# A change to a kernel

A Trainium2 kernel in raw Bass. Each change is traced through the code before it is run; then its result is given, and at the end why.

## The inputs

From the reference program:

~~~python
kernel_name = 'mk_decoder_postln_d1_seqx_r8_4095b5'
~~~

The reference program's inputs, by name, type and shape:

~~~text
x: float32 [64, 128, 128]
ctx_1024: float32 [64, 120, 128]
L0_attn_Wq: float32 [128, 128]
L0_attn_bq: float32 [128]
L0_attn_Wk: float32 [128, 128]
L0_attn_bk: float32 [128]
L0_attn_Wv: float32 [128, 128]
L0_attn_bv: float32 [128]
L0_attn_Wo: float32 [128, 128]
L0_attn_bo: float32 [128]
L0_xattn_ln_m_g: float32 [128]
L0_xattn_ln_m_b: float32 [128]
L0_xattn_ln_l_g: float32 [128]
L0_xattn_ln_l_b: float32 [128]
L0_xattn_Wq: float32 [128, 1024]
L0_xattn_Wkv: float32 [128, 2048]
L0_xattn_Wout: float32 [1024, 128]
L0_ffn_gate_w: float32 [8, 128]
L0_ffn_w_gate: float32 [8, 128, 176]
L0_ffn_w_up: float32 [8, 128, 176]
L0_ffn_w_down: float32 [8, 176, 128]
L0_ffn_sw_gate: float32 [128, 352]
L0_ffn_sw_up: float32 [128, 352]
L0_ffn_sw_down: float32 [352, 128]
~~~

## The kernel

This version passes the check below. Parts that the changes do not touch are left out, as marked.

~~~python
from contextlib import ExitStack
import concourse.bass as bass
from concourse import mybir
F32 = mybir.dt.float32
F32R = mybir.dt.float32r
ALU = mybir.AluOpType
ACT = mybir.ActivationFunctionType
AX = mybir.AxisListType.X
P = 128
EXPERTS = 8
B = 64
S = 128
D = 128
C = 120
H = 16
EPS = 1e-5
def wait(engine, semaphore, count):
    if not isinstance(count, int) or count > 0:
        engine.wait_ge(semaphore, count)
def wait_apart(engine, opened, *waits):
    waits = [(semaphore, count if isinstance(count, int) else engine.to_reg(count)) for semaphore, count in waits]
    engine.wait_ge(opened, 1)
    for semaphore, count in waits:
        wait(engine, semaphore, count)
def pipelined(engine, step, count=B, head=4, tail=4):
# ... lines 26 to 32 left out
def there(s, count=B):
    return not isinstance(s, int) or 0 <= s < count
def landed(s, parity):
    return (s - parity) * 8 + 16
class Room:
    def __init__(self, nc, stack, tag):
        self.nc, self.stack, self.tag = nc, stack, tag
    def sbuf(self, name, shape, dtype=F32):
        return self.stack.enter_context(self.nc.sbuf_tensor(f"{self.tag}_{name}", shape, dtype))
    def psum(self, name, shape):
        return self.stack.enter_context(self.nc.psum_tensor(f"{self.tag}_{name}", shape, F32))
    def sem(self, name):
        return self.stack.enter_context(self.nc.semaphore(f"{self.tag}_{name}"))
def constants(nc, ident, tri):
    with ExitStack() as stack:
        room = Room(nc, stack, "const")
# ... lines 49 to 52 left out
        def _(pool):
            nc.gpsimd.memset(ident[:], 0.0).then_inc(filled, 1)
            nc.gpsimd.memset(tri[:], 1.0).then_inc(filled, 1)
# ... lines 56 to 61 left out
class LaterWeights:
    def __init__(self, nc, stack, gains, w_q, w_kv, w_out, gate_w, w_gate, w_up, w_down, sw_gate, sw_up, sw_down):
        room = Room(nc, stack, "w")
        I = w_q.shape[1]
        F, FS = w_gate.shape[2], sw_gate.shape[1]
        FE = EXPERTS * F
        FA = FE + FS
# ... lines 69 to 75 left out
        self.rows = room.sbuf("rows", [P, 2, FA])
# ... lines 77 to 84 left out
    def load(self, sp):
        gains, w_q, w_kv, w_out, gate_w, w_gate, w_up, w_down, sw_gate, sw_up, sw_down = self.sources
        sp.dma_start(self.wq[:], w_q).then_inc(self.attention_loaded, 16)
        sp.dma_start(self.wkv[:], w_kv).then_inc(self.attention_loaded, 16)
        sp.dma_start(self.wo[:], w_out.rearrange("(j p) d -> p j d", p=P)).then_inc(self.attention_loaded, 16)
        for n, g in enumerate(gains):
            sp.dma_start(self.gain[:, n:n + 1], g.rearrange("(d o) -> d o", o=1)).then_inc(self.gains_loaded, 16)
        sp.dma_start(self.gw_rows[:], gate_w).then_inc(self.gate_loaded, 16)
        for n, (w, sw) in enumerate(((w_gate, sw_gate), (w_up, sw_up))):
            sp.dma_start(self.rows[:, n, 0:self.FE].rearrange("p (e f) -> p e f", f=self.F),
                         w.rearrange("e d f -> d e f")).then_inc(self.mlps_loaded, 16)
            sp.dma_start(self.rows[:, n, self.FE:self.FA], sw).then_inc(self.mlps_loaded, 16)
        full, at = self.FS // P, self.expert_blocks
        sp.dma_start(self.down[:, 0:at, :], w_down.rearrange("e f d -> (e f) d").rearrange("(n p) d -> p n d", p=P)
                     ).then_inc(self.down_loaded, 16)
        sp.dma_start(self.down[:, at:at + full, :], sw_down[0:full * P].rearrange("(n p) d -> p n d", p=P)
# ... lines 101 to 107 stand in the diff
    PAIRS = B // 2
    with ExitStack() as stack:
# ... lines 110 to 125 stand in the diff
        numden = room.sbuf("numden", [P, 2, NE, H])
# ... lines 127 to 167 stand in the diff
        def here(s):
            return there(s, PAIRS)
        def rows_of(dram, s, rows):
            return dram[bass.ds(s * 2, 2), rows, :].rearrange("b s d -> s b d")
        @block.sync
        def _(sp):
# ... lines 174 to 218 stand in the diff
                        k_u = qk[:, 1 - par, u, D:QK].rearrange("p (h d) -> p h d", h=H)
                        v_u = v[:, 1 - par, u].rearrange("p (h e) -> p e h", h=H)
                        nc.gpsimd.tensor_tensor(kv[:, u], k_u.unsqueeze(1).broadcast_to([P, E, H, E]),
                                                v_u.unsqueeze(3).broadcast_to([P, E, H, E]), ALU.mult
                                                ).then_inc(kv_ready, 1)
# ... lines 224 to 284 stand in the diff
                        dve.wait_ge(cum_psum, s2 * 2 + u + 1)
                        q_u = qk[:, par, u, 0:D].rearrange("p (o f) -> p o f", o=1).broadcast_to([P, E, D])
                        nc.vector.tensor_tensor(prod[:, u, 0:E].rearrange("p e h d -> p e (h d)"),
                                                ps_cum[:, u, :].rearrange("p (e f) -> p e f", e=E), q_u, ALU.mult
                                                ).then_inc(cum_taken, 1)
# ... lines 290 to 312 stand in the diff
                    wait(dve, x1_ready, (s3 - 1) * 2)
# ... lines 314 to 357 stand in the diff
            pe.wait_ge(w_loaded, 64)
            for n in range(4):
# ... lines 360 to 365 stand in the diff
                    wait(pe, turned_ready, t)
                if here(t):
                    pe.wait_ge(x_loaded[par], landed(t, par))
                    for u in range(2):
                        last = nc.tensor.transpose(ps_t[:, u * S:(u + 1) * S], x_rows[:, par, u, :], ident[:])
                if here(s3):
                    pe.wait_ge(att_ready, s3 + 1)
                    for u in range(2):
                        last = nc.tensor.transpose(ps_t[:, (2 + u) * S:(3 + u) * S],
                                                   att[:, u].rearrange("p h e -> p (h e)"), ident[:])
                if there(t, STEPS):
# ... lines 377 to 386 stand in the diff
                    pe.wait_ge(sum_ready, s3)
                if here(t):
                    for u in range(2):
                        last = nc.tensor.matmul(ps_vy[:, u * D:(u + 1) * D], turned[:, u, :], w[:, QK:3 * D],
                                                start=True, stop=True)
                if here(s3):
# ... lines 393 to 395 left out
                if there(t, STEPS):
                    last.then_inc(vy_psum, 1)
                if here(s1):
                    pe.wait_ge(qk_ready, s1 + 1)
                    wait(pe, den_taken, s1)
                    nc.tensor.matmul(ps_den[:, 0:2 * D], tri[:], qk[:, 1 - par, :, D:QK], start=True, stop=True
                                     ).then_inc(den_psum, 1)
                    for u in range(2):
                        pe.wait_ge(kv_ready, s1 * 2 + u + 1)
                        wait(pe, cum_taken, s1 * 2 - 1 + u)
                        flat = kv[:, u].rearrange("p e h d -> p (e h d)")
                        for n in range(2):
                            last = nc.tensor.matmul(ps_cum[:, u, n * 512:(n + 1) * 512], tri[:],
                                                    flat[:, n * 512:(n + 1) * 512], start=True, stop=True)
                        last.then_inc(cum_psum, 1)
            pipelined(pe, step, PAIRS, 4, 4)
def split_product(nc, out, stationary, moving, first=True, last=True):
# ... lines 413 to 419 stand in the diff
    KT = K // 2
    PAIRS = H // 2
    UNITS = 2 * PAIRS
    ROUNDS = B // 2
    with ExitStack() as stack:
        room = Room(nc, stack, "x")
# ... lines 426 to 430 left out
        nk = room.sbuf("nk", [KT, 2, 2, 2, D])
# ... lines 432 to 439 left out
        probT = room.sbuf("probT", [KT, 2, 2, 2, S])
        outT = room.sbuf("outT", [P, 2, 2, PAIRS // 2, S])
        hsum = room.sbuf("hsum", [P, 2, D])
        stat = room.sbuf("stat", [P, 2, 6])
# ... lines 444 to 450 stand in the diff
        ps_O = room.psum("ps_O", [P, 2, 512])
        ps_G = room.psum("ps_G", [P, 512])
# ... lines 453 to 459 stand in the diff
        kT_psum, kT_ready = room.sem("kT_psum"), room.sem("kT_ready")
        kT_hi_ready, kT_lo_ready = room.sem("kT_hi_ready"), room.sem("kT_lo_ready")
        G_psum, G_hi_ready, G_lo_ready = room.sem("G_psum"), room.sem("G_hi_ready"), room.sem("G_lo_ready")
# ... lines 463 to 467 left out
        sum_ready, stat_ready, mom_ready = room.sem("sum_ready"), room.sem("stat_ready"), room.sem("mom_ready")
        half_ready, vare_ready, rstd_ready = room.sem("half_ready"), room.sem("vare_ready"), room.sem("rstd_ready")
        xnew_ready, x2_ready = room.sem("xnew_ready"), room.sem("x2_ready")
        block = stack.enter_context(nc.Block())
        def rounds(engine, body):
            with engine.Fori(0, ROUNDS // 2) as i:
                for parity in range(2):
# ... lines 475 to 492 stand in the diff
            pool.wait_ge(half_ready, 1)
            pool.sem_inc(x2_ready, 2)
            def split_keys(n, par):
                wait_apart(pool, half_ready, (kT_ready, n + 1))
                nc.gpsimd.tensor_copy(kT_part[0][:, par], kT_full[:]).then_inc(kT_hi_ready, 1)
# ... lines 498 to 509 stand in the diff
                wait_apart(pool, half_ready, (xnew_ready, n + 1))
# ... lines 511 to 519 stand in the diff
            for k in range(2):
                pool.wait_ge(ones_ready, k + 1)
                nc.gpsimd.affine_select(out=view, in_=view, compare_op=ALU.not_equal, fill=1.0, base=-k * EXPERTS,
                                        pattern=[[-1, EXPERTS], [0, later.F]], channel_multiplier=1
                                        ).then_inc(ones_ready, 1)
            pool.wait_ge(ones_ready, 3)
            nc.gpsimd.tensor_copy(later.spread[:], built).then_inc(spread_ready, 1)
            pool.wait_ge(later.mlps_loaded, 64)
            for n, part in enumerate((later.gate_part, later.up_part)):
                nc.gpsimd.tensor_copy(part[0][:], later.rows[:, n, :]).then_inc(part_ready, 1)
# ... lines 530 to 536 left out
        def _(act):
            for n in range(4):
                act.wait_ge(wT_psum, n + 1)
                dst = (wqT, wkT)[n // 2]
                nc.scalar.copy(dst[:, n % 2 * 4:n % 2 * 4 + 4, :], ps_S[:, n % 2, :]).then_inc(wT_ready, 1)
# ... lines 542 to 545 left out
            act.wait_ge(later.attention_loaded, 48)
            nc.scalar.copy(wv_part[0][:], wkv[:, I:2 * I]).then_inc(wv_hi_ready, 1)
            def G_hi(n, pair):
                act.wait_ge(G_psum, n + 1)
                nc.scalar.copy(G_part[0][:, pair], ps_G[:]).then_inc(G_hi_ready, 1)
            def V_copy(n, hf, u, tile):
                act.wait_ge(V_psum, n + 1)
                nc.scalar.copy(V[:, hf, u, tile, :], ps_V[0:KT, :]).then_inc(V_ready, 1)
            def exponentials(n, k):
                act.wait_ge(max_ready, n + 1)
                for h in range(2):
                    nc.scalar.activation(prob[:, k, h, :], ps_S[:, k, h * K:(h + 1) * K], ACT.Exp,
                                         bias=nmax[:, k, h:h + 1], accum_out=total[:, k, h:h + 1]).then_inc(exp_ready, 1)
            def out_copy(u, hf, n):
                act.wait_ge(O_psum, n + 1)
                nc.scalar.copy(outT[:, u, hf], ps_O[:, u, :]).then_inc(outT_ready, 1)
            def body(r, par):
                unit = r * UNITS
                for s in range(UNITS):
                    act.wait_ge(T_psum, unit + s + 1)
                    nc.scalar.copy(probT[:, s % 2], ps_T[0:KT, s % 2, :]).then_inc(probT_ready, 1)
# ... lines 567 to 585 left out
        def _(dve):
# ... lines 587 to 592 left out
            dve.wait_ge(wv_hi_ready, 1)
            nc.vector.tensor_tensor(wv_part[1][:], wkv[:, I:2 * I], wv_part[0][:].bitcast(F32), ALU.subtract
                                    ).then_inc(wv_lo_ready, 1)
            dve.wait_ge(later.gains_loaded, 64)
            def keys(n):
                dve.wait_ge(kT_psum, n + 1)
                wait(dve, kT_lo_ready, n)
                rows = ps_V[:, 0:2 * K].rearrange("p (u k) -> p u k", u=2)
# ... lines 601 to 606 stand in the diff
                                        G_part[0][:, pair].bitcast(F32).rearrange("p h u q -> p (h u q)"), ALU.subtract
                                        ).then_inc(G_lo_ready, 1)
            def maxima(n, k):
# ... lines 610 to 619 left out
            def residual(r):
                dve.wait_ge(y_psum, r + 1)
                dve.wait_ge(x2_ready, r * 2 + 2)
                nc.vector.tensor_tensor(hsum[:].rearrange("p u d -> p (u d)"), ps_G[:, 0:2 * D],
                                        X[:, bass.ds(r * 2 * D, 2 * D)], ALU.add).then_inc(sum_ready, 1)
                dve.wait_ge(sum_ready, r + 2)
                for u in range(2):
                    nc.vector.bn_stats(stat[:, u, :], hsum[:, u, :]).then_inc(stat_ready, 1)
                for u in range(2):
                    wait_apart(dve, wv_hi_ready, (stat_ready, r * 2 + u + 1))
                    nc.vector.bn_aggr(mom[:, u, :], stat[:, u, :]).then_inc(mom_ready, 1)
            def body(r, par):
                unit = r * UNITS
                for s in range(UNITS):
                    if s:
                        normal(unit + s + 1, (s + 1) % 2)
# ... lines 636 to 646 stand in the diff
            dve.sem_inc(sum_ready, 1)
            for k in range(2):
                maxima(k, k)
# ... lines 650 to 653 left out
        def _(pe):
            pe.wait_ge(later.attention_loaded, 48)
# ... lines 656 to 671 left out
                                            wkT[odd:odd + DH, jj, :], start=True, stop=True)
                last.then_inc(M_psum, 1)
# ... lines 674 to 680 stand in the diff
                        last = nc.tensor.transpose(ps_V[:, at:at + KT], nk[:, par, u, tile, :], ident[0:KT, 0:KT])
                last.then_inc(kT_psum, 1)
            def make_G(pair, keys_par, j):
                for h in range(2):
                    last = split_product(nc, ps_G[:, h * 256:(h + 1) * 256], [m[:, 2 * j + h, :] for m in M_part],
                                         [k[:, keys_par, :, C:K] for k in kT_part])
# ... lines 687 to 700 left out
            def body(r, par):
                unit = r * UNITS
                for s in range(UNITS):
# ... lines 704 to 712 left out
                    if u == 0:
                        pe.wait_ge(G_lo_ready, r * PAIRS + ahead + 1)
# ... lines 715 to 718 left out
                    if u == 0:
                        if s == 0:
                            pe.wait_ge(sum_ready, r + 1)
# ... lines 722 to 743 left out
                pe.wait_ge(G_lo_ready, r * PAIRS + 10)
# ... lines 745 to 763 left out
GROUP = 4
# ... lines 765 to 767 left out
def experts(nc, X, ident, later, out):
    FE, FA = later.FE, later.FA
    NB = later.blocks
    NE = later.expert_blocks
    TOP = -16.0
    ROUTE_AT = 8
    STEPS = 21
# ... lines 775 to 777 left out
    rows_of = [min(P, FA - n * P) for n in range(NB)]
    with ExitStack() as stack:
        room = Room(nc, stack, "e")
# ... lines 781 to 787 left out
        shifted, score, rest, equal, order, first, second, both, picked = (
# ... lines 789 to 791 left out
        c_rows = room.sbuf("c_rows", [P, GROUP, 2 * EXPERTS], F32R)
# ... lines 793 to 799 left out
        stat = room.sbuf("stat", [P, GROUP, 6])
        mom = room.sbuf("mom", [P, GROUP, 2])
        vare = room.sbuf("vare", [P, GROUP])
        rstd = room.sbuf("rstd", [P, GROUP])
        half = room.sbuf("half", [P, GROUP])
# ... lines 805 to 811 left out
        half_ready = room.sem("half_ready")
# ... lines 813 to 822 left out
        sum_ready, stat_ready, mom_ready = room.sem("sum_ready"), room.sem("stat_ready"), room.sem("mom_ready")
        vare_ready, rstd_ready, result_ready = room.sem("vare_ready"), room.sem("rstd_ready"), room.sem("result_ready")
# ... lines 825 to 828 left out
        def here(s):
            return there(s, GROUPS)
# ... lines 831 to 842 left out
        def _(pool):
# ... lines 844 to 848 left out
            def hidden_lo(s, n):
                rows = rows_of[n]
# ... lines 851 to 873 left out
        def _(act):
# ... lines 875 to 881 left out
            def hidden_hi(s, n):
                rows = rows_of[n]
# ... lines 884 to 917 left out
        def _(dve):
# ... lines 919 to 955 left out
            def step(t, par):
                s1, s2 = t - 1, t - 2
                for n in range(NB):
# ... lines 959 to 961 left out
                    if here(s1):
                        rows = rows_of[n]
# ... lines 964 to 967 left out
                        first = act_up if n < NE else hidden
# ... lines 969 to 999 left out
                    if ROUTE_AT <= n and here(t):
                        blocks = NB - ROUTE_AT
                        if n == ROUTE_AT:
                            dve.wait_ge(score_ready, t + 1)
                            wait(dve, c_psum, t)
                        first_k, end_k = ((n + i - ROUTE_AT) * len(routing) // blocks for i in range(2))
                        for k in range(first_k, end_k):
                            back, operation = routing[k]
                            dve.wait_ge(routed, t * STEPS + k + 2 - back)
# ... lines 1009 to 1011 left out
        def _(pe):
            pe.wait_ge(later.gate_loaded, 16)
            nc.tensor.transpose(ps_m[:, 0:EXPERTS], later.gw_rows[:], ident[0:EXPERTS, 0:EXPERTS]).then_inc(gw_psum, 1)
            pe.wait_ge(gw_lo_ready, 1)
            pe.wait_ge(down_lo_ready, 2)
            def project_down(s, n):
                rows = rows_of[n]
# ... lines 1019 to 1023 left out
            def spread_weights(s, n, par):
                pe.wait_ge(cT_ready, s + 1)
                wait(pe, scaled_ready, s * NE + n - 1 if n else s * NE)
                nc.tensor.matmul(ps_c[:, n % 2, :], spread[:, n * P:(n + 1) * P], cT[:, par, :], start=True, stop=True
                                 ).then_inc(spread_psum, 1)
            def step(t, par):
                s1, s2 = t - 1, t - 2
                for n in range(NB):
                    if here(s1):
                        rows = rows_of[n]
                        xT = [x[:, 1 - par, :] for x in xT_part]
                        wait(pe, silu_ready, s1 * NB + n - 1)
# ... lines 1036 to 1039 left out
                        wait(pe, act_ready, s1 * NB + n - 1)
# ... lines 1041 to 1044 left out
                    if n == 0 and here(s1):
                        pe.wait_ge(routed, (s1 + 1) * STEPS)
# ... lines 1047 to 1052 left out
                    if n == LAG and here(s1):
                        wait(pe, yT_ready, s1)
                    if n >= LAG and here(s1):
                        project_down(s1, n - LAG)
                    if n == LAG and here(s2):
                        pe.wait_ge(yT_ready, s2 + 1)
                        wait(pe, lo_ready, s2 + 3 if not isinstance(s2, int) else min(s2 + 3, GROUPS))
# ... lines 1060 to 1062 left out
                    if n == 1 and here(t):
                        pe.wait_ge(x_ready, t + 1)
                        wait(pe, cT_ready, t)
# ... lines 1066 to 1068 left out
                    if n == 4 and here(t):
                        pe.wait_ge(lo_ready, t + 1)
                        wait(pe, sum_ready, t - 1)
                        split_product(nc, ps_m[0:EXPERTS, :], [g[:] for g in gw_part], [x[:, par, :] for x in xT_part]
                                      ).then_inc(logitT_psum, 1)
                    if n == 5 and here(t):
                        wait_apart(pe, down_lo_ready, (logitT_ready, t + 1))
                        for k in range(GROUP):
                            last = nc.tensor.transpose(ps_m[:, k * EXPERTS:(k + 1) * EXPERTS],
                                                       logitT[:, k * S:(k + 1) * S], ident[0:EXPERTS, 0:EXPERTS])
                        last.then_inc(logit_psum, 1)
# ... lines 1080 to 1086 stand in the diff
        tri = stack.enter_context(nc.sbuf_tensor("tri", [P, P], F32))
# ... lines 1088 to 1095 stand in the diff
          "L0_xattn_Wq", "L0_xattn_Wkv", "L0_xattn_Wout", "L0_ffn_gate_w", "L0_ffn_w_gate", "L0_ffn_w_up",
          "L0_ffn_w_down", "L0_ffn_sw_gate", "L0_ffn_sw_up", "L0_ffn_sw_down"]
def kernel(**inputs):
# ... lines 1099 to 1111 left out
~~~

## The check

Each version is built for the chip and then run in the instruction-level simulator with its race detector on. The run must end, and the outputs must be finite and agree with the reference within bounds. A version can fail by a data race, a semaphore race, a deadlock, NaN or inf, wrong values, a read of memory that it has not written, or a refusal by the build. The simulator fills memory that was never written with NaN and refuses most reads of bytes that still belong to an earlier tile.

## Change 1, to the kernel above

~~~diff
--- before.py
+++ after.py
@@ -101,7 +101,7 @@
                      ).then_inc(self.down_loaded, 16)
         sp.dma_start(self.down[0:self.FS - full * P, at + full, :], sw_down[full * P:self.FS]
                      ).then_inc(self.down_loaded, 16)
-def linear_attention(nc, X, nkv, ident, tri, x, ctx, weights, biases, later):
+def linear_attention(nc, X, lat, ident, tri, x, weights, biases, later):
     E = D // H
     NE = E + 1
     QK = 2 * D
@@ -110,16 +110,18 @@
         room = Room(nc, stack, "lin")
         w_rows = room.sbuf("w_rows", [P, 4, D])
         w = room.sbuf("w", [P, 4 * D])
-        b_qkv = room.sbuf("b_qkv", [P, 3 * D])
+        b_qk = room.sbuf("b_qk", [1, QK])
+        b_qk_part = [room.sbuf(f"b_qk_{n}", [1, QK], F32R) for n in ("hi", "lo")]
+        b_v = room.sbuf("b_v", [P, D])
+        ones = room.sbuf("ones", [1, P], F32R)
         b_o = room.sbuf("b_o", [P, D])
         x_rows = room.sbuf("x_rows", [P, 2, 2, D])
-        c_rows = room.sbuf("c_rows", [C, 2, 2, D])
         turned = room.sbuf("turned", [P, 4, S])
-        z = room.sbuf("z", [P, 2, 2, QK])
+        pos = room.sbuf("pos", [P, 2, 2 * QK])
         v = room.sbuf("v", [P, 2, 2, D])
-        mag = room.sbuf("mag", [P, 2, QK])
-        dec = room.sbuf("dec", [P, 2, QK])
-        log = room.sbuf("log", [P, 2, QK])
+        mag = room.sbuf("mag", [P, 2 * QK])
+        dec = room.sbuf("dec", [P, 2 * QK])
+        log = room.sbuf("log", [P, 2 * QK])
         qk = room.sbuf("qk", [P, 2, 2, QK])
         kv = room.sbuf("kv", [P, 2, E, H, E])
         prod = room.sbuf("prod", [P, 2, NE, H, E])
@@ -127,41 +129,37 @@
         inv = room.sbuf("inv", [P, 2, H])
         att = room.sbuf("att", [P, 2, H, E])
         res = room.sbuf("res", [P, 2, 2, D])
-        stat = room.sbuf("stat", [P, 4, 6])
-        mom = room.sbuf("mom", [P, 2, 4, 2])
-        square = room.sbuf("square", [P, 2, 6])
-        scale = room.sbuf("scale", [P, 2, 6])
-        shift = room.sbuf("shift", [P, 2, 6])
-        half = room.sbuf("half", [P, 6])
+        stat = room.sbuf("stat", [P, 2, 6])
+        mom = room.sbuf("mom", [P, 2, 2, 2])
+        square = room.sbuf("square", [P, 2, 4])
+        scale = room.sbuf("scale", [P, 2, 4])
+        shift = room.sbuf("shift", [P, 2, 4])
+        half = room.sbuf("half", [P, 4])
         nlat = room.sbuf("nlat", [P, 2, 2, D])
-        nctx = room.sbuf("nctx", [C, 2, 2, D])
         ps_t = room.psum("ps_t", [P, 512])
         ps_qk = room.psum("ps_qk", [P, 512])
         ps_vy = room.psum("ps_vy", [P, 512])
         ps_cum = room.psum("ps_cum", [P, 2, 1024])
         ps_den = room.psum("ps_den", [P, 512])
-        w_loaded, bqkv_loaded, bo_loaded = room.sem("w_loaded"), room.sem("bqkv_loaded"), room.sem("bo_loaded")
+        w_loaded, bqk_loaded, bvo_loaded = room.sem("w_loaded"), room.sem("bqk_loaded"), room.sem("bvo_loaded")
         res_loaded = [room.sem(f"res_loaded{n}") for n in range(4)]
         x_loaded = [room.sem(f"x_loaded{n}") for n in range(2)]
-        c_loaded = [room.sem(f"c_loaded{n}") for n in range(2)]
         lat_stored = [room.sem(f"lat_stored{n}") for n in range(2)]
-        ctx_stored = [room.sem(f"ctx_stored{n}") for n in range(2)]
         wT_psum, wT_ready = room.sem("wT_psum"), room.sem("wT_ready")
-        half_ready, mom_ready = room.sem("half_ready"), room.sem("mom_ready")
+        half_ready, ones_ready = room.sem("half_ready"), room.sem("ones_ready")
+        b_hi_ready, b_lo_ready = room.sem("b_hi_ready"), room.sem("b_lo_ready")
         t_psum, turned_ready = room.sem("t_psum"), room.sem("turned_ready")
         qk_psum, vy_psum = room.sem("qk_psum"), room.sem("vy_psum")
-        z_ready, v_ready = room.sem("z_ready"), room.sem("v_ready")
+        pos_ready, v_ready, vb_ready = room.sem("pos_ready"), room.sem("v_ready"), room.sem("vb_ready")
         mag_ready, dec_ready, log_ready = room.sem("mag_ready"), room.sem("dec_ready"), room.sem("log_ready")
         qk_ready, kv_ready = room.sem("qk_ready"), room.sem("kv_ready")
         den_psum, cum_psum = room.sem("den_psum"), room.sem("cum_psum")
         den_taken, cum_taken = room.sem("den_taken"), room.sem("cum_taken")
         numden_ready, inv_ready, att_ready = room.sem("numden_ready"), room.sem("inv_ready"), room.sem("att_ready")
         bias_added, sum_ready = room.sem("bias_added"), room.sem("sum_ready")
-        stat_ready = room.sem("stat_ready")
-        cstat_ready = room.sem("cstat_ready")
+        stat_ready, mom_ready = room.sem("stat_ready"), room.sem("mom_ready")
         square_ready, scale_ready, shift_ready = (room.sem(n) for n in ("square_ready", "scale_ready", "shift_ready"))
-        x1_ready, nlat_ready, nctx_ready = room.sem("x1_ready"), room.sem("nlat_ready"), room.sem("nctx_ready")
-        ymom_ready, cmom_ready = room.sem("ymom_ready"), room.sem("cmom_ready")
+        x1_ready, nlat_ready = room.sem("x1_ready"), room.sem("nlat_ready")
         block = stack.enter_context(nc.Block())
         QUART = B // 4
         STEPS = PAIRS + 3
@@ -174,45 +172,41 @@
             for n, weight in enumerate(weights):
                 sp.dma_start(w_rows[:, n, :], weight).then_inc(w_loaded, 16)
             def step(t, par):
-                s2, s5 = t - 2, t - 5
-                if here(s2):
-                    sp.wait_ge(nctx_ready, s2 * 2 + 2)
-                    sp.dma_start(rows_of(nkv, s2, slice(0, C)), nctx[:, par]).then_inc(ctx_stored[par], 16)
+                s5 = t - 5
                 if here(s5):
                     sp.wait_ge(nlat_ready, s5 * 2 + 2)
-                    sp.dma_start(rows_of(nkv, s5, slice(C, C + S)), nlat[:, 1 - par]).then_inc(lat_stored[1 - par], 16)
+                    sp.dma_start(rows_of(lat, s5, slice(0, S)), nlat[:, 1 - par]).then_inc(lat_stored[1 - par], 16)
                 if here(t):
                     wait(sp, t_psum, t - 1)
                     sp.dma_start(x_rows[:, par], rows_of(x, t, slice(0, S))).then_inc(x_loaded[par], 16)
-                    wait(sp, nctx_ready, t * 2 - 2)
-                    sp.dma_start(c_rows[:, par], rows_of(ctx, t, slice(0, C))).then_inc(c_loaded[par], 16)
                 if isinstance(t, int) and t == 5:
                     later.load(sp)
             pipelined(sp, step, PAIRS, 6, 6)
             for par in range(2):
                 sp.wait_ge(lat_stored[par], 16 * PAIRS // 2)
-                sp.wait_ge(ctx_stored[par], 16 * PAIRS // 2)
         @block.gpsimd
         def _(pool):
             nc.gpsimd.memset(half[:], -0.5).then_inc(half_ready, 1)
-            nc.gpsimd.memset(mom[:], 1.0).then_inc(half_ready, 1)
-            pool.wait_ge(half_ready, 2)
-            pool.wait_ge(bo_loaded, 16)
+            nc.gpsimd.memset(ones[:].bitcast(F32), 1.0).then_inc(ones_ready, 1)
+            pool.wait_ge(half_ready, 1)
+            pool.wait_ge(bvo_loaded, 32)
             for n in range(4):
                 pool.wait_ge(res_loaded[n], 16)
             def step(t, par):
-                s1 = t - 1
-                if there(s1, STEPS):
-                    pool.wait_ge(square_ready, s1 * 2 + 2)
-                    wait(pool, shift_ready, s1 * 2 - 2)
-                    wait(pool, x1_ready, (s1 - 4) * 2)
-                    nc.gpsimd.tensor_tensor(scale[:, 1 - par, :], square[:, 1 - par, :], half[:], ALU.pow
+                s1, s4 = t - 1, t - 4
+                if here(s4):
+                    pool.wait_ge(square_ready, s4 * 2 + 2)
+                    wait(pool, x1_ready, s4 * 2 - 2)
+                    nc.gpsimd.tensor_tensor(scale[:, par, :], square[:, par, :], half[:], ALU.pow
                                             ).then_inc(scale_ready, 1)
                 if here(s1):
                     pair = X[:, bass.ds(s1 * 2 * D, 2 * D)]
                     nc.gpsimd.tensor_tensor(pair.rearrange("p (b d) -> p b d", b=2), pair.rearrange("p (b d) -> p b d", b=2),
                                             b_o[:].unsqueeze(1).broadcast_to([P, 2, D]), ALU.add).then_inc(bias_added, 1)
                     pool.wait_ge(v_ready, s1 + 1)
+                    nc.gpsimd.tensor_tensor(v[:, 1 - par], v[:, 1 - par], b_v[:].unsqueeze(1).broadcast_to([P, 2, D]),
+                                            ALU.add).then_inc(vb_ready, 1)
+                    pool.wait_ge(vb_ready, s1 + 1)
                     pool.wait_ge(qk_ready, s1 + 1)
                     for u in range(2):
                         wait(pool, cum_psum, s1 * 2 - 1 + u)
@@ -224,61 +218,59 @@
             pipelined(pool, step, PAIRS, 6, 4)
         @block.scalar
         def _(act):
-            for n in range(3):
-                act.dma_start(b_qkv[:, n * D:(n + 1) * D],
-                              biases[n].rearrange("(o d) -> o d", o=1).broadcast_to([P, D])).then_inc(bqkv_loaded, 16)
-            act.dma_start(b_o[:], biases[3].rearrange("(o d) -> o d", o=1).broadcast_to([P, D])).then_inc(bo_loaded, 16)
+            for n in range(2):
+                act.dma_start(b_qk[:, n * D:(n + 1) * D], biases[n].rearrange("(o d) -> o d", o=1)
+                              ).then_inc(bqk_loaded, 16)
+            for b, n in ((b_v, 2), (b_o, 3)):
+                act.dma_start(b[:], biases[n].rearrange("(o d) -> o d", o=1).broadcast_to([P, D])
+                              ).then_inc(bvo_loaded, 16)
             for n in range(4):
                 act.dma_start(X[:, n * QUART * D:(n + 1) * QUART * D].rearrange("s (b d) -> s b d", d=D),
                               x[n * QUART:(n + 1) * QUART].rearrange("b s d -> s b d")).then_inc(res_loaded[n], 16)
             act.wait_ge(wT_psum, 1)
             nc.scalar.copy(w[:], ps_t[:]).then_inc(wT_ready, 1)
             def step(t, par):
-                s1, s3, s4 = t - 1, t - 3, t - 4
+                s3, s4 = t - 3, t - 4
                 if there(t, STEPS):
                     first, last = (0 if here(t) else 2), (4 if here(s3) else 2)
                     act.wait_ge(t_psum, t + 1)
                     nc.scalar.copy(turned[:, first:last, :], ps_t[:, first * S:last * S]).then_inc(turned_ready, 1)
-                if there(s1, STEPS):
-                    act.wait_ge(shift_ready, s1 * 2 + 2)
                 def normalise(out, rows, column, ready):
-                    height = C if column in (2, 3) else P
-                    nc.scalar.activation(out, rows, ACT.Identity, bias=shift[0:height, 1 - par, column:column + 1],
-                                         scale=scale[0:height, 1 - par, column:column + 1]).then_inc(ready, 1)
-                if here(s1):
-                    wait(act, ctx_stored[1 - par], landed(s1, 1 - par) - 16)
-                    for u in range(2):
-                        normalise(nctx[:, 1 - par, u, :], c_rows[:, 1 - par, u, :], 2 + u, nctx_ready)
+                    nc.scalar.activation(out, rows, ACT.Identity, bias=shift[:, par, column:column + 1],
+                                         scale=scale[:, par, column:column + 1]).then_inc(ready, 1)
                 if here(s4):
+                    act.wait_ge(shift_ready, s4 + 1)
                     wait(act, lat_stored[par], landed(s4, par) - 16)
                     for u in range(2):
-                        normalise(nlat[:, par, u, :], res[:, par, u, :], 4 + u, nlat_ready)
+                        normalise(nlat[:, par, u, :], res[:, par, u, :], 2 + u, nlat_ready)
                     for u in range(2):
                         normalise(X[:, bass.ds((s4 * 2 + u) * D, D)], res[:, par, u, :], u, x1_ready)
                 if here(t):
-                    act.wait_ge(z_ready, t + 1)
+                    act.wait_ge(qk_psum, t + 1)
                     wait(act, dec_ready, t)
-                    nc.scalar.activation(mag[:], z[:, par], ACT.Abs).then_inc(mag_ready, 1)
+                    nc.scalar.activation(mag[:], ps_qk[:], ACT.Abs).then_inc(mag_ready, 1)
+                    wait(act, qk_ready, t - 1)
+                    nc.scalar.activation(pos[:, par], ps_qk[:], ACT.Relu).then_inc(pos_ready, 1)
                     act.wait_ge(mag_ready, t + 1)
                     wait(act, log_ready, t)
                     nc.scalar.activation(dec[:], mag[:], ACT.Exp, scale=-1.0).then_inc(dec_ready, 1)
+                    act.wait_ge(vy_psum, t + 1)
+                    wait(act, sum_ready, s3 + 1)
+                    wait(act, kv_ready, t * 2 - 2)
+                    nc.scalar.copy(v[:, par].rearrange("p u d -> p (u d)"), ps_vy[:, 0:2 * D]).then_inc(v_ready, 1)
                     act.wait_ge(dec_ready, t + 1)
                     wait(act, qk_ready, t)
                     nc.scalar.activation(log[:], dec[:], ACT.Ln, bias=1.0).then_inc(log_ready, 1)
             pipelined(act, step, PAIRS, 4, 4)
         @block.vector
         def _(dve):
-            dve.wait_ge(bqkv_loaded, 48)
-            dve.wait_ge(half_ready, 2)
-            def stats(rows, source, first, ready):
-                for u in range(2):
-                    nc.vector.bn_stats(stat[0:rows, first + u, :], source(u)).then_inc(ready, 1)
-            def moments(rows, par, first, ready, s, done):
-                for u in range(2):
-                    wait_apart(dve, half_ready, (ready, s * 2 + u + 1))
-                    nc.vector.bn_aggr(mom[0:rows, par, first + u, :], stat[0:rows, first + u, :]).then_inc(done, 1)
+            dve.wait_ge(bqk_loaded, 32)
+            nc.vector.tensor_copy(b_qk_part[0][:], b_qk[:]).then_inc(b_hi_ready, 1)
+            dve.wait_ge(b_hi_ready, 1)
+            nc.vector.tensor_tensor(b_qk_part[1][:], b_qk[:], b_qk_part[0][:].bitcast(F32), ALU.subtract
+                                    ).then_inc(b_lo_ready, 1)
             def step(t, par):
-                s1, s2, s3 = t - 1, t - 2, t - 3
+                s1, s2, s3, s4 = t - 1, t - 2, t - 3, t - 4
                 if here(s2):
                     wait(dve, numden_ready, s2)
                     for u in range(2):
@@ -290,23 +282,18 @@
                     nc.vector.tensor_tensor(prod[:, :, E].rearrange("p u h d -> p u (h d)"),
                                             ps_den[:, 0:2 * D].rearrange("p (u f) -> p u f", u=2), qk[:, par, :, 0:D],
                                             ALU.mult).then_inc(den_taken, 1)
-                if there(s1, STEPS):
-                    dve.wait_ge(scale_ready, s1 + 1)
-                    wait(dve, x1_ready, (s1 - 4) * 2)
-                    for columns, rows in ((slice(0, 4), slice(0, 4)), (slice(4, 6), slice(0, 2))):
-                        nc.vector.scalar_tensor_tensor(shift[:, 1 - par, columns], mom[:, 1 - par, rows, 0], -1.0,
-                                                       scale[:, 1 - par, columns], ALU.mult, ALU.mult
-                                                       ).then_inc(shift_ready, 1)
+                if here(s4):
+                    dve.wait_ge(scale_ready, s4 + 1)
+                    wait(dve, x1_ready, s4 * 2 - 2)
+                    nc.vector.scalar_tensor_tensor(shift[:, par, :].rearrange("p (k u) -> p k u", k=2),
+                                                   mom[:, par, :, 0].unsqueeze(1).broadcast_to([P, 2, 2]), -1.0,
+                                                   scale[:, par, :].rearrange("p (k u) -> p k u", k=2), ALU.mult,
+                                                   ALU.mult).then_inc(shift_ready, 1)
                 if here(s1):
                     dve.wait_ge(log_ready, s1 + 1)
                     wait(dve, den_psum, s1 - 1)
-                    nc.vector.scalar_tensor_tensor(qk[:, 1 - par], z[:, 1 - par], 0.0, log[:], ALU.max, ALU.add
-                                                   ).then_inc(qk_ready, 1)
-                if here(t):
-                    dve.wait_ge(qk_psum, t + 1)
-                    nc.vector.tensor_tensor(z[:, par], ps_qk[:].rearrange("p (u f) -> p u f", u=2),
-                                            b_qkv[:, 0:QK].unsqueeze(1).broadcast_to([P, 2, QK]), ALU.add
-                                            ).then_inc(z_ready, 1)
+                    nc.vector.tensor_tensor(qk[:, 1 - par].rearrange("p u f -> p (u f)"), pos[:, 1 - par], log[:], ALU.add
+                                            ).then_inc(qk_ready, 1)
                 if here(s3):
                     dve.wait_ge(vy_psum, t + 1)
                     dve.wait_ge(bias_added, s3 + 1)
@@ -314,44 +301,33 @@
                     nc.vector.tensor_tensor(res[:, 1 - par], ps_vy[:, 2 * D:4 * D].rearrange("p (u f) -> p u f", u=2),
                                             X[:, bass.ds(s3 * 2 * D, 2 * D)].rearrange("p (u f) -> p u f", u=2), ALU.add
                                             ).then_inc(sum_ready, 1)
-                if here(t):
-                    dve.wait_ge(vy_psum, t + 1)
-                    wait(dve, kv_ready, t * 2 - 2)
-                    nc.vector.tensor_tensor(v[:, par], ps_vy[:, 0:2 * D].rearrange("p (u f) -> p u f", u=2),
-                                            b_qkv[:, QK:3 * D].unsqueeze(1).broadcast_to([P, 2, D]), ALU.add
-                                            ).then_inc(v_ready, 1)
                 if here(s3):
-                    wait_apart(dve, half_ready, (sum_ready, s3 + 1), (ymom_ready, s3 * 2))
-                    stats(P, lambda u: res[:, 1 - par, u, :], 0, stat_ready)
+                    wait_apart(dve, b_lo_ready, (sum_ready, s3 + 1), (mom_ready, s3 * 2))
+                    for u in range(2):
+                        nc.vector.bn_stats(stat[:, u, :], res[:, 1 - par, u, :]).then_inc(stat_ready, 1)
                 if here(s2):
                     dve.wait_ge(den_taken, s2 + 1)
                     wait(dve, att_ready, s2)
                     nc.vector.tensor_reduce(numden[:], prod[:], AX, ALU.add).then_inc(numden_ready, 1)
                 if here(s3):
-                    moments(P, par, 0, stat_ready, s3, ymom_ready)
-                if here(t):
-                    wait_apart(dve, half_ready, (c_loaded[par], landed(t, par)), (cmom_ready, t * 2))
-                    stats(C, lambda u: c_rows[:, par, u, :], 2, cstat_ready)
+                    for u in range(2):
+                        wait_apart(dve, b_lo_ready, (stat_ready, s3 * 2 + u + 1))
+                        nc.vector.bn_aggr(mom[:, 1 - par, u, :], stat[:, u, :]).then_inc(mom_ready, 1)
                 if here(s2):
                     dve.wait_ge(numden_ready, s2 + 1)
                     nc.vector.reciprocal(inv[:], numden[:, :, E, :]).then_inc(inv_ready, 1)
-                if here(t):
-                    moments(C, par, 2, cstat_ready, t, cmom_ready)
                 if here(s2):
                     dve.wait_ge(inv_ready, s2 + 1)
                     wait(dve, t_psum, t)
                     nc.vector.tensor_tensor(att[:].rearrange("p u h e -> p u e h"), numden[:, :, 0:E, :],
                                             inv[:].unsqueeze(2).broadcast_to([P, 2, E, H]), ALU.mult
                                             ).then_inc(att_ready, 1)
-                if there(t, STEPS):
-                    if here(s3):
-                        dve.wait_ge(ymom_ready, s3 * 2 + 2)
-                    if here(t):
-                        dve.wait_ge(cmom_ready, t * 2 + 2)
-                    nc.vector.tensor_scalar(square[:, par, 0:4], mom[:, par, :, 1], EPS, None, ALU.add
+                if here(s3):
+                    dve.wait_ge(mom_ready, s3 * 2 + 2)
+                    nc.vector.tensor_scalar(square[:, 1 - par, 0:2], mom[:, 1 - par, :, 1], EPS, None, ALU.add
                                             ).then_inc(square_ready, 1)
-                    nc.vector.tensor_scalar(square[:, par, 4:6], mom[:, par, 0:2, 1], 1.0 + EPS, EPS * EPS, ALU.mult,
-                                            ALU.add).then_inc(square_ready, 1)
+                    nc.vector.tensor_scalar(square[:, 1 - par, 2:4], mom[:, 1 - par, :, 1], 1.0 + EPS, EPS * EPS,
+                                            ALU.mult, ALU.add).then_inc(square_ready, 1)
             pipelined(dve, step, PAIRS, 6, 4)
         @block.tensor
         def _(pe):
@@ -360,6 +336,8 @@
                 last = nc.tensor.transpose(ps_t[:, n * D:(n + 1) * D], w_rows[:, n, :], ident[:])
             last.then_inc(wT_psum, 1)
             pe.wait_ge(wT_ready, 1)
+            pe.wait_ge(b_lo_ready, 1)
+            pe.wait_ge(ones_ready, 1)
             def step(t, par):
                 s1, s3 = t - 1, t - 3
                 if there(t, STEPS):
@@ -377,10 +355,12 @@
                     last.then_inc(t_psum, 1)
                     pe.wait_ge(turned_ready, t + 1)
                 if here(t):
-                    wait(pe, z_ready, t)
+                    wait(pe, pos_ready, t)
                     for u in range(2):
-                        last = nc.tensor.matmul(ps_qk[:, u * QK:(u + 1) * QK], turned[:, u, :], w[:, 0:QK],
-                                                start=True, stop=True)
+                        out = ps_qk[:, u * QK:(u + 1) * QK]
+                        nc.tensor.matmul(out, ones[:], b_qk_part[1][:], start=True, stop=False)
+                        nc.tensor.matmul(out, ones[:], b_qk_part[0][:], start=False, stop=False)
+                        last = nc.tensor.matmul(out, turned[:, u, :], w[:, 0:QK], start=False, stop=True)
                     last.then_inc(qk_psum, 1)
                     wait(pe, v_ready, t)
                 if there(s3 - 1, PAIRS):
@@ -413,7 +393,7 @@
     nc.tensor.matmul(out, stationary[0], moving[1], start=first, stop=False)
     nc.tensor.matmul(out, stationary[1], moving[0], start=False, stop=False)
     return nc.tensor.matmul(out, stationary[0], moving[0], start=False, stop=last)
-def cross_attention(nc, X, nkv, ident, later):
+def cross_attention(nc, X, lat, ctx, ident, later):
     DH = 64
     I = H * DH
     K = C + S
@@ -444,7 +424,11 @@
         mom = room.sbuf("mom", [P, 2, 2])
         vare = room.sbuf("vare", [P, 2])
         rstd = room.sbuf("rstd", [P, 2])
-        half = room.sbuf("half", [P, 1])
+        cstat = room.sbuf("cstat", [C, 2, 6])
+        cmom = room.sbuf("cmom", [C, 2, 2])
+        cvare = room.sbuf("cvare", [C, 2])
+        crstd = room.sbuf("crstd", [C, 2])
+        half = room.sbuf("half", [P, 2])
         xnew = room.sbuf("xnew", [P, 2, D])
         ps_S = room.psum("ps_S", [P, 2, 512])
         ps_T = room.psum("ps_T", [P, 2, 512])
@@ -453,7 +437,10 @@
         ps_V = room.psum("ps_V", [P, 512])
         ones_ready, spread_ready = room.sem("ones_ready"), room.sem("spread_ready")
         part_ready = room.sem("part_ready")
-        nk_loaded = [room.sem(f"nk_loaded{n}") for n in range(2)]
+        ctx_loaded = [room.sem(f"ctx_loaded{n}") for n in range(2)]
+        lat_loaded = [room.sem(f"lat_loaded{n}") for n in range(2)]
+        cstat_ready, cmom_ready, cvare_ready = room.sem("cstat_ready"), room.sem("cmom_ready"), room.sem("cvare_ready")
+        crstd_ready, ctx_ready = room.sem("crstd_ready"), room.sem("ctx_ready")
         wT_psum, wT_ready = room.sem("wT_psum"), room.sem("wT_ready")
         M_psum, M_hi_ready, M_lo_ready = room.sem("M_psum"), room.sem("M_hi_ready"), room.sem("M_lo_ready")
         wv_hi_ready, wv_lo_ready = room.sem("wv_hi_ready"), room.sem("wv_lo_ready")
@@ -475,18 +462,25 @@
                     body(i * 2 + parity, parity)
         @block.sync
         def _(sp):
-            def load(r, b, par):
-                for u in range(2):
-                    sp.dma_start(nk[:, par, u], nkv[bass.ds(b + u, 1)].rearrange("o (t k) d -> k (o t) d", t=2)
-                                 ).then_inc(nk_loaded[par], 16)
-            load(0, 0, 0)
-            load(1, 2, 1)
+            def load(b, par):
+                pair = bass.ds(b, 2)
+                sp.dma_start(nk[0:C, par, :, 0, :], ctx[pair].rearrange("b s d -> s b d")).then_inc(ctx_loaded[par], 16)
+                sp.dma_start(nk[C:KT, par, :, 0, :], lat[pair, 0:KT - C, :].rearrange("b s d -> s b d")
+                             ).then_inc(lat_loaded[par], 16)
+                sp.dma_start(nk[:, par, :, 1, :], lat[pair, KT - C:S, :].rearrange("b s d -> s b d")
+                             ).then_inc(lat_loaded[par], 16)
+            load(0, 0)
+            load(2, 1)
             with sp.Fori(1, ROUNDS // 2) as i:
                 for par in range(2):
                     sp.wait_ge(kT_psum, i * 2 + par - 1)
-                    load(i * 2 + par, i * 4 + par * 2, par)
-            sp.wait_ge(kT_psum, ROUNDS - 1)
-            load(ROUNDS, 0, 0)
+                    load(i * 4 + par * 2, par)
+            for par in range(2):
+                sp.wait_ge(kT_psum, ROUNDS - 1 + par)
+                load(par * 2, par)
+            for par in range(2):
+                sp.wait_ge(ctx_loaded[par], (ROUNDS // 2 + 1) * 16)
+                sp.wait_ge(lat_loaded[par], (ROUNDS // 2 + 1) * 32)
         @block.gpsimd
         def _(pool):
             nc.gpsimd.memset(half[:], -0.5).then_inc(half_ready, 1)
@@ -498,12 +492,22 @@
                 pool.wait_ge(kT_hi_ready, n + 1)
                 nc.gpsimd.tensor_tensor(kT_part[1][:, par], kT_full[:], kT_part[0][:, par].bitcast(F32), ALU.subtract
                                         ).then_inc(kT_lo_ready, 1)
+            def normalise_context(n, par):
+                wait_apart(pool, half_ready, (cmom_ready, n * 2 + 2))
+                nc.gpsimd.tensor_scalar(cvare[:], cmom[:, :, 1], EPS, None, ALU.add).then_inc(cvare_ready, 1)
+                pool.wait_ge(cvare_ready, n + 1)
+                nc.gpsimd.tensor_tensor(crstd[:], cvare[:], half[0:C, :], ALU.pow).then_inc(crstd_ready, 1)
+                wait_apart(pool, half_ready, (crstd_ready, n + 1))
+                for u in range(2):
+                    rows = nk[0:C, par, u, 0, :]
+                    nc.gpsimd.tensor_scalar(rows, rows, cmom[:, u, 0:1], crstd[:, u:u + 1], ALU.subtract, ALU.mult
+                                            ).then_inc(ctx_ready, 1)
             def normalise(r, u):
                 n = r * 2 + u
                 wait_apart(pool, half_ready, (mom_ready, n + 1))
                 nc.gpsimd.tensor_scalar(vare[:, u:u + 1], mom[:, u, 1:2], EPS, None, ALU.add).then_inc(vare_ready, 1)
                 pool.wait_ge(vare_ready, n + 1)
-                nc.gpsimd.tensor_tensor(rstd[:, u:u + 1], vare[:, u:u + 1], half[:], ALU.pow).then_inc(rstd_ready, 1)
+                nc.gpsimd.tensor_tensor(rstd[:, u:u + 1], vare[:, u:u + 1], half[:, 0:1], ALU.pow).then_inc(rstd_ready, 1)
                 wait_apart(pool, half_ready, (rstd_ready, n + 1))
                 nc.gpsimd.tensor_scalar(xnew[:, u, :], hsum[:, u, :], mom[:, u, 0:1], rstd[:, u:u + 1], ALU.subtract,
                                         ALU.mult).then_inc(xnew_ready, 1)
@@ -511,9 +515,12 @@
                 nc.gpsimd.tensor_copy(X[:, bass.ds(n * D, D)], xnew[:, u, :]).then_inc(x2_ready, 1)
             def body(r, par):
                 split_keys(r + 1, 1 - par)
+                normalise_context(r + 2, par)
                 normalise(r, 0)
                 normalise(r, 1)
+            normalise_context(0, 0)
             split_keys(0, 0)
+            normalise_context(1, 1)
             built = outT[:].rearrange("p u n j q -> p (u n j q)")[:, 0:later.FE]
             view = built.rearrange("p (e f) -> p e f", f=later.F)
             nc.gpsimd.memset(built, 0.0).then_inc(ones_ready, 1)
@@ -601,6 +608,13 @@
                 nc.vector.tensor_scalar(kT_full[:, :, 0:C], rows[:, :, 0:C], gain[:, 0:1], gain[:, 1:2], ALU.mult, ALU.add)
                 nc.vector.tensor_scalar(kT_full[:, :, C:K], rows[:, :, C:K], gain[:, 2:3], gain[:, 3:4], ALU.mult, ALU.add
                                         ).then_inc(kT_ready, 1)
+            def context_moments(n, par):
+                wait_apart(dve, wv_hi_ready, (ctx_loaded[par], landed(n, par)), (ctx_ready, n * 2))
+                for u in range(2):
+                    nc.vector.bn_stats(cstat[:, u, :], nk[0:C, par, u, 0, :]).then_inc(cstat_ready, 1)
+                for u in range(2):
+                    wait_apart(dve, wv_hi_ready, (cstat_ready, n * 2 + u + 1))
+                    nc.vector.bn_aggr(cmom[:, u, :], cstat[:, u, :]).then_inc(cmom_ready, 1)
             def G_lo(n, pair):
                 dve.wait_ge(G_hi_ready, n + 1)
                 nc.vector.tensor_tensor(G_part[1][:, pair].rearrange("p h u q -> p (h u q)"), ps_G[:],
@@ -636,11 +650,15 @@
                     maxima(unit + s + 2, s % 2)
                     if s == 4:
                         keys(r + 1)
+                    if s == 5:
+                        context_moments(r + 2, par)
                     if s % 2 == 0:
                         G_lo(r * PAIRS + s // 2 + 2, s // 2 % 2)
                 normal(unit + UNITS + 1, 1)
                 residual(r)
+            context_moments(0, 0)
             keys(0)
+            context_moments(1, 1)
             for j in range(2):
                 G_lo(j, j)
             dve.wait_ge(G_lo_ready, 2)
@@ -674,7 +692,8 @@
             pe.wait_ge(M_lo_ready, 4)
             pe.wait_ge(wv_lo_ready, 1)
             def keys(n, par):
-                pe.wait_ge(nk_loaded[par], (n - par) * 16 + 32)
+                pe.wait_ge(ctx_ready, n * 2 + 2)
+                pe.wait_ge(lat_loaded[par], (n - par) * 16 + 32)
                 for u in range(2):
                     for tile in range(2):
                         at = u * K + tile * KT
@@ -1080,7 +1099,7 @@
             run(pe, step)
 def decoder(nc, x, ctx, Wq, bq, Wk, bk, Wv, bv, Wo, bo, m_g, m_b, l_g, l_b, xWq, xWkv, xWout,
             gate_w, w_gate, w_up, w_down, sw_gate, sw_up, sw_down, out):
-    nkv = nc.dram_tensor("normalised_keys", (B, C + S, D), F32, kind="Internal").ap()
+    lat = nc.dram_tensor("latents", (B, S, D), F32, kind="Internal").ap()
     with ExitStack() as stack:
         X = stack.enter_context(nc.sbuf_tensor("X", [P, B * D], F32))
         ident = stack.enter_context(nc.sbuf_tensor("ident", [P, P], F32))
@@ -1088,8 +1107,8 @@
         later = LaterWeights(nc, stack, (m_g, m_b, l_g, l_b), xWq, xWkv, xWout, gate_w, w_gate, w_up, w_down, sw_gate,
                              sw_up, sw_down)
         constants(nc, ident, tri)
-        linear_attention(nc, X, nkv, ident, tri, x, ctx, (Wq, Wk, Wv, Wo), (bq, bk, bv, bo), later)
-        cross_attention(nc, X, nkv, ident, later)
+        linear_attention(nc, X, lat, ident, tri, x, (Wq, Wk, Wv, Wo), (bq, bk, bv, bo), later)
+        cross_attention(nc, X, lat, ctx, ident, later)
         experts(nc, X, ident, later, out)
 INPUTS = ["x", "ctx_1024", "L0_attn_Wq", "L0_attn_bq", "L0_attn_Wk", "L0_attn_bk", "L0_attn_Wv", "L0_attn_bv",
           "L0_attn_Wo", "L0_attn_bo", "L0_xattn_ln_m_g", "L0_xattn_ln_m_b", "L0_xattn_ln_l_g", "L0_xattn_ln_l_b",
~~~

### Trace

1. The hunks in order.
- Signature: `nkv`, `ctx` give way to `lat`.
- Linear buffers: `b_qk`, two F32R parts, `b_v`, `ones`; `c_rows`, `z`, `nctx` go; `pos` arrives; `stat`, `mom`, `square`, `scale`, `shift` shrink.
- Semaphores: `pos_ready`, `vb_ready`, `b_hi_ready`, `b_lo_ready`, `ones_ready` arrive; `z_ready`, `nctx_ready`, `cmom_ready` go.
- Sync: context loads and stores go.
- Pool: `pow` moves to s4; a bias add on `v` arrives.
- Scalar: Abs and Relu read `ps_qk`; a copy makes `v`.
- Vector: statistics at s3, shift at s4.
- Tensor: bias enters `ps_qk` by ones matmuls.
- Cross: context is loaded raw into `nk[0:C]`, normalised in place by Pool with moments from Vector.
- Decoder: `lat` is (B, S, D).

2. Space: `b_qkv` 1536 B, `c_rows` 2048, `z` 4096, `nctx` 2048 leave. `b_qk` and its parts cost 3×1024, `b_v` 512, `ones` 512, `pos` 4096. The linear part shrinks. The cross part grows by under 200 bytes. No PSUM tensor changes.

3. `ps_qk` accumulation. The u=0 group runs start to stop, then u=1 begins with `start=True` in the same bank. The Trainium skill's PSUM page says a first matmul clears bits over the bank, not data; u=0 is finished, so its sums stay. The ones matmuls have K=1, M=128, N=256, both operands F32R, and the third is F32 with `w` and `turned`. `w` and `turned` are F32 tiles declared without a dtype, as before. Mixed dtypes occur between instructions only, never inside one. `ones` is F32R, written by a `memset` through `bitcast(F32)`; 1.0 is exact in any rounding. Could the builder demand an F32R producer? `outT` and others are written as F32R by copies, while `constants` is hidden; the bitcast write is a point the printed lines do not settle. The value itself is representable.

4. Bias parts: Vector waits `bqk_loaded` 32 (two loads of 16), writes hi, waits `b_hi_ready`, writes lo. `b_qk[:, n*D:(n+1)*D]` from `biases[n]` is [1,128]. PE waits `b_lo_ready` 1 and `ones_ready` 1, so hi is covered through Vector's own wait. Lo plus hi rebuilds the bias.

5. `ps_qk` readers. Abs waits `qk_psum` t+1; Relu follows on the same engine, PE's next write waits `pos_ready` t. At t=1 that is 1, raised by Relu of pair 0. Is Abs finished by then? Scalar is strict FIFO, Relu issues after Abs; moreover PE at t=1 waits `turned_ready` 2, an Act instruction issued after Act's `mag_ready` wait at t=0. Closed. Abs and Relu are one engine, so no bank collision with another.

6. `pos` has two slots. Relu of t writes `pos[:, par]`, last read by qk of pair t-2; `wait(act, qk_ready, t - 1)` means pairs up to t-2 are done. `mag`: Abs waits `dec_ready` t. `dec` waits `log_ready` t, `log` waits `qk_ready` t. Could these cycle? At step t, Act waits `qk_ready` t, which Vector raises in its step t from `log_ready` t, raised in Act's step t-1. Vector before that in step t does s2 work needing `cum_psum` (t-2)*2+2, raised in PE's step t-1, and `scale_ready` for s4.

7. Deadlock through the `v` copy. Act at t waits `sum_ready` s3+1 = t-2, raised by Vector in its step t for pair t-3. Vector's sum needs `vy_psum` t+1, `bias_added` t-2, and `x1_ready` (t-4)*2. `x1_ready` up to pair t-5 only needs Act's step t-1. This wait keeps Act off bank `ps_vy` until Vector has read it. And Vector's read is after `vy_psum`, which PE raises after `pe.wait_ge(...)`. Closed for collision at s3 present. For t=0..2, s3+1 is ≤0, no wait and no Vector read.
PE's next write at t+1 waits `v_ready` t+1 and `sum_ready` s3 in its own step, the value of all earlier sums. For t beyond PAIRS, Act makes no copy.

8. Vector at step t before the sum: qk at s1 waits `log_ready` t, from Act step t-1. Shift at s4 waits `scale_ready` t-3, Pool step t needs `square_ready` (t-4)*2+2 = 2t-6, raised in Vector step t-1 (pair t-4 via s3). Pool's s4 branch opens Pool's step t, after Pool step t-1 whose kv needs `qk_ready` t-1 and `cum_psum`; those come from step t-1 and step t-2 work. Act step t waits `shift_ready` t-3 from Vector's step t. Vector's shift waits `x1_ready` (t-4)*2-2: written `s4 * 2 - 2`. Act raised 2*s4 in steps through t-1. Fine.

9. Slots of `scale`, `shift`, `mom`, `square`. Pair s3 writes `[1-par]`; at t+1 it is s4 with par flipped, so `[par]` there equals the same slot. Scale slot reuse: pair p overwrites p-2, read by shift p-2 and by Act's x1 of p-2. `x1_ready` 2p-2 means pairs through p-2 done (2(p-1)). Closed. `mom[p]` overwrites p-2, read by shift p-2 on Vector at step p+2; written at step p+3, one engine in order with other Vector waits between. Does the race detector need a semaphore? Vector waits `scale_ready` p and `x1_ready` 2(p-1)… at step p+3 the shift is of pair p-1, waiting `x1_ready` 2p-4; the pair-p sum waits `(s3-1)*2` = 2p-2, and Act's x1 of p-2 follows `shift_ready` p-1. Closed by that. `square[p]` rewritten: Pool's scale p-2 precedes shift p-2, same chain.

10. `shift` dims: `mom[:, par, :, 0]` is [P,2], unsqueezed to [P,1,2], broadcast [P,2,2]; scale columns k=0 for x1, k=1 for nlat. Column u and 2+u match Act. Squares: var+eps, then var(1+eps)+eps². The second normalisation of x1 has variance var/(var+eps), giving the product 1/sqrt(var + eps(var+eps)). Correct.

11. Pool on `v`: waits `v_ready` s1+1, adds `b_v` in place, then waits `vb_ready`. Pool waits `bvo_loaded` 32, two loads. Act rewrites the slot after `kv_ready` t*2-2, pairs through t-2. Closed. `half_ready` dropped to 1, one memset on that semaphore.
Also `kv` and `den` still use `qk` alone; `qk` rewrite waits `den_psum` s1-1, `prod` reads on the same Vector are covered by its own wait `den_taken` s2+1 in step t-1, and Pool's k_u reads of pair s1-2 precede `kv_ready`. PE's cum of that pair follows, and Vector took `cum_psum` in its s2 work at step t-1. Closed.

12. Remaining waits with removed names: PE `wait(pe, z_ready, t)` replaced. Vector's `res[:, 1-par]` wait on `x1_ready` covers nlat too, since x1 follows nlat on Act. Sync store reads `nlat[:, 1-par]` at s5 while Act reuses on `lat_stored`. x loads: `t_psum` t-1 still guards. `wait_apart(dve, b_lo_ready, ...)` merely needs an already passed semaphore of 1. Act's Abs is emitted with `mag_ready`, Relu with `pos_ready`. Good.

13. Cross loads. KT=124, C=120; `nk[C:KT]` partitions 120–123 by DMA, legal. K order: tile 0 is ctx 0–119 then lat 0–3, tile 1 is lat 4–127. Matches old concatenation. Lat count per load 32; two loads in flight on one slot's semaphore? Loads of one slot are separated by `kT_psum`, and PE waited the full 32 beforehand: `keys(n)`: (n-par)*16+32 = 32 for n=0, 64 for n=2. Closed. `landed(n, par)` = (n-par)*8+16: 16, 32. Closed. Increments per slot: first, 15 in the loop, one tail: 17 = ROUNDS//2+1. Final waits match.

14. Rounds 32 and 33: body(31) calls `keys(32)` and `normalise_context(33)`, `context_moments(33)`. Sync's tail loads 32 after `kT_psum` 31 and 33 after `kT_psum` 32; keys(31) is in PE's round 30, raising 32. Vector's context_moments(r+2) at s=5 comes after keys(r+1). Slot par of r+2 equals slot of r, freed at `kT_psum` r+1. Loaded before. Closed.

15. In-place hazard and order: Vector's wait carries `ctx_ready` n*2, so `cstat`, `cmom` are free. `cvare` rewrite: Pool waits `cmom_ready` after that chain, whose `ctx_ready` proves earlier reads. Pool's write to `nk` after `cmom_ready` n*2+2, all stats done since aggr waited. PE's transposes wait `ctx_ready` n*2+2. The sync DMA then waits `kT_psum`. `cmom[:, u, 0:1]` and `crstd[:, u:u+1]` are both F32.

16. Deadlock in cross: Pool body r: split_keys(r+1) needs `kT_ready`, then context r+2 needs Vector s=5 of round r, then normalise needs residual r, last on Vector. Vector at s=6, 7 needs no Pool result of the new kind; keys' `kT_lo_ready` n precedes. PE keys(r+1) needs `ctx_ready` 2r+4: contexts 0..r+1, from Pool body r-1. Pool there finishes normalise(r-1) later, after context. Closed. Startup: Vector context_moments(0), keys(0), context_moments(1), the last waiting `ctx_ready` 2; Pool context(0), split(0), context(1). Vector's keys(0) needs PE's keys(0), which needs `ctx_ready` 2. Consistent, no cycle.

17. Pool `pow` through `tensor_tensor` with `half[0:C, :]` [120,2] and `crstd` [120,2] agree. `rstd` uses `half[:, 0:1]`. The one memset of `half` covers both. DRAM `lat` is written in an earlier block whose sync waits `lat_stored` in full, 16·16 each.

18. Riskiest: Act's copy out of `ps_vy` beside Vector's residual read, closed by `wait(act, sum_ready, s3 + 1)`; next the F32R `ones` written through a bitcast. The semaphores, slots and values traced agree; the forecast is a pass, with the hidden builder rules on F32R as the remaining doubt.

Verdict before the run: it passes the check (chance of passing: 75 in 100).

### Result

The version passed the check.

## Why change 1 passed

A near version failed with a data race:

~~~text
RaceCondition: Single-core race (core 0)
WRITE(e_act_up) without proper synchronization with prior op WRITE(x_nk) that updates x_lat_loaded1 to 544, but this WRITE only waited on x_lat_loaded1 >= 512. The prior op is SDMA packets on HWDGE queue of SP (qSPDynamicHW) engines 0,1,2,3 (#184 on engine 0).
Prior Instruction I-1209 :  SP DMACopy out=[dt.float32@x_nk_set+640:[[1024, 124], [256, 2], [1, 128]]] in=[dt.float32@latents_set+33280:[[128, 124], [16384, 2], [1, 128]]] queue=qSPDynamicHW mode=Copy oob_is_err=True cce_op=AluOpType.bypass single_packet=False ant_dge_precooked=True  update:S[x_lat_loaded1]+=16
[cut]
~~~

From that version to this one:

~~~diff
--- before.py
+++ after.py
@@ -479,4 +479,7 @@
                 sp.wait_ge(kT_psum, ROUNDS - 1 + par)
                 load(par * 2, par)
+            for par in range(2):
+                sp.wait_ge(ctx_loaded[par], (ROUNDS // 2 + 1) * 16)
+                sp.wait_ge(lat_loaded[par], (ROUNDS // 2 + 1) * 32)
         @block.gpsimd
         def _(pool):
~~~

The weak place is the end of `cross_attention`: loads that nothing in the room consumes. Vector and Pool run two rounds ahead, so `context_moments(r + 2, par)` reaches 33 and sync must issue the tail `load(par * 2, par)` for both slots.

For slot 1, Vector's wait on round 33 covers the context rows: `landed(33, 1)` is 272 = 17 × 16. The latent rows have no such reader. The last odd `keys` that PE needs is 31, waiting (31 − 1) × 16 + 32 = 512, while 17 loads of 32 bring `lat_loaded[1]` to 544.

The message shows those numbers: `x_lat_loaded1` goes to 544, and the later write of `e_act_up` has waited only for 512. Its prior DMA is the tail one: `x_nk_set+640` is slot 1, tile 1, and `latents_set+33280` is batch 2, row 4. `experts` reuses those bytes.

`sp.wait_ge(lat_loaded[par], (ROUNDS // 2 + 1) * 32)` waits for 544 before sync leaves the block. The deciding rule comes from the message, and the Trainium skill's DMA page agrees: only the full count means that the data has landed. The passing kernel had one tail load, `load(ROUNDS, 0, 0)`, on slot 0, and no odd one.

On a chip. No chip run of this version is shown, and a pass in the simulator leaves that open.

The trace in hindsight. The forecast was right. Step 13 counted 17 loads per slot and wrote "Final waits match", which is the protecting line, but did not say that `lat_loaded[1]` at 544 has no other waiter or that a later room reuses `nk`. Step 14 closed round 33 by the load order alone. Step 18 named `ps_vy` as the riskiest place instead.

Step 3 is false in "`outT` and others are written as F32R by copies": the printed `outT` has no dtype argument, so it is F32. Step 11 is false in "`kv` and `den` still use `qk` alone": Pool's `kv` product multiplies `k_u`, a view of `qk`, by `v_u`, a view of `v`; only `den` uses `qk` alone. Step 16 looks at Vector's s=6 and 7 only, although `UNITS` is 16 and s runs to 15; the only new call in Vector's body stands at s=5, so its conclusion holds.

The result settles, for the build and the simulator, step 3's doubt about `ones` written through a bitcast. Step 14 relies on PE's call of `keys`, which stands in left-out lines.

To carry over. When a prefetch is made to run a round further ahead, check for each semaphore of the surplus last load that someone waits for its full count before the next room reuses the buffer; a load with no consumer has no wait of its own.
